# A hand-synchronised five-stage software pipeline over 32 batches for a two-layer gated cross-attention and expert block

A Trainium2 kernel in raw Bass, reviewed for correctness before it was run.

## The reference

~~~python
import numpy as np
import jax
import jax.numpy as jnp
def _softmax(x, axis=-1):
    return jax.nn.softmax(x, axis=axis)
def _gelu(x):
    return jax.nn.gelu(x, approximate=True)
def _silu(x):
    return jax.nn.silu(x)
def _sigmoid(x):
    return jax.nn.sigmoid(x)
def _layernorm(x, axis=-1, eps=1e-05):
    m = jnp.mean(x, axis=axis, keepdims=True)
    v = jnp.var(x, axis=axis, keepdims=True)
    return (x - m) / jnp.sqrt(v + eps)
def _scatter_add(tgt, idx, src, axis=0):
    return tgt.at[idx].add(src)
def _segment_sum(src, seg, n):
    return jax.ops.segment_sum(src, seg, n)
kernel_name = 'mk_flamingo_gated_d2_seqx_r4_d5ae61'
def setup_inputs(seed: int=0):
    np.random.seed(seed)
    _w = jnp.asarray
    def _rec_inputs():
        import jax
        import jax.numpy as jnp
        _rk = jax.random.key(seed)
        x = 7.22e-05 + 1 * jax.random.normal(jax.random.fold_in(_rk, 1), (32, 128, 256), jnp.float32)
        _lenS = 128 - jax.random.randint(jax.random.fold_in(_rk, 7), (32,), 0, max(1, 128 // 4) + 1, jnp.int32)
        _lenS2 = 128 - jax.random.randint(jax.random.fold_in(_rk, 8), (32,), 0, max(1, 128 // 4) + 1, jnp.int32)
        _ctx_1024P = jax.random.normal(jax.random.fold_in(_rk, 11), (32, 16, 256), jnp.float32)
        _ctx_1024c = jax.random.dirichlet(jax.random.fold_in(_rk, 511), 0.3 * jnp.ones((16,), jnp.float32), (32, 128))
        _ctx_1024t = jnp.einsum('bsk,bkd->bsd', _ctx_1024c, _ctx_1024P)
        _ctx_1024t = _ctx_1024t * jax.lax.rsqrt(jnp.mean(jnp.square(_ctx_1024t)) + 1e-12) * 0.953939
        ctx_1024 = 4.13588e-05 + 0.999923 * (_ctx_1024t + 0.3 * jax.random.normal(jax.random.fold_in(_rk, 611), (32, 128, 256), jnp.float32))
        _g = jax.random.normal(jax.random.fold_in(_rk, 9001), (2, 2), jnp.float32)
        _g = jnp.sign(_g) * jnp.maximum(jnp.abs(_g), 1.0) + (_g == 0) * 1.0
        g_xattn = _g[0]
        g_ffn = _g[1]
        return (x, ctx_1024, g_xattn, g_ffn)
    x, ctx_1024, g_xattn, g_ffn = _rec_inputs()
    def _L0_xattn_setup():
        import jax, jax.numpy as jnp
        import numpy as np
        THETA = 10000.0
        SCALE_BASE = 512.0
        GAMMA = 0.96875
        def _dup_interleave(x):
            return jnp.repeat(x, 2, axis=-1)
        def _xpos(x, offset, inverse_scale):
            L, d = (x.shape[-2], x.shape[-1])
            half = d // 2
            base = (jnp.arange(0, d, 2, dtype=x.dtype) + 0.4 * d) / (1.4 * d)
            pos = jnp.arange(offset, offset + L, dtype=x.dtype)
            scale = base[None, :] ** (pos[:, None] / SCALE_BASE)
            freqs = 1.0 / THETA ** (jnp.arange(half, dtype=x.dtype) / half)
            sin_in = pos[:, None] * freqs[None, :]
            if inverse_scale:
                scale = 1.0 / scale
            sin = _dup_interleave(jnp.sin(sin_in) * scale)
            cos = _dup_interleave(jnp.cos(sin_in) * scale)
            rot = jnp.stack((-x[..., 1::2], x[..., ::2]), axis=-1).reshape(x.shape)
            return x * cos + rot * sin
        def _decay_mask(L, gamma, dtype):
            u = jnp.arange(L, dtype=dtype)[:, None]
            v = jnp.arange(L, dtype=dtype)[None, :]
            return jnp.where(u >= v, gamma ** (u - v), jnp.zeros((), dtype))
        key = jax.random.key(seed)
        ks = jax.random.split(key, 6)
        B, L, E = (2, 1024, 256)
        query = jax.random.normal(ks[0], (B, L, E), jnp.float32)
        k_in = jax.random.normal(ks[1], (B, L, E), jnp.float32)
        value = jax.random.normal(ks[2], (B, L, E), jnp.float32)
        s = 1.0 / np.sqrt(E)
        Wq = jax.random.normal(ks[3], (E, E), jnp.float32) * s
        Wk = jax.random.normal(ks[4], (E, E), jnp.float32) * s
        Wv = jax.random.normal(ks[5], (E, E), jnp.float32) * s
        return {'query': query, 'key': k_in, 'value': value, 'Wq': Wq, 'Wk': Wk, 'Wv': Wv}
    _L0_xattn_all = _L0_xattn_setup()
    _L0_xattn_in = {k: v for k, v in _L0_xattn_all.items() if k in ('Wq', 'Wk', 'Wv')}
    del _L0_xattn_all
    def _L0_ffn_setup():
        import jax, jax.numpy as jnp
        import numpy as np
        IN_DIM = 256
        OUT_DIM = 256
        NUM_EXPERTS = 8
        TOP_K = 2
        key = jax.random.key(seed)
        ks = jax.random.split(key, 5)
        s = 1.0 / np.sqrt(IN_DIM)
        x = jax.random.normal(ks[0], (4, 512, IN_DIM), dtype=jnp.float32)
        Wg = jax.random.uniform(ks[1], (IN_DIM, NUM_EXPERTS), jnp.float32, -s, s)
        bg = jnp.zeros((NUM_EXPERTS,), jnp.float32)
        We = jax.random.uniform(ks[2], (NUM_EXPERTS, OUT_DIM, IN_DIM), jnp.float32, -s, s)
        be = jax.random.uniform(ks[3], (NUM_EXPERTS, OUT_DIM), jnp.float32, -s, s)
        return {'x': x, 'Wg': Wg, 'bg': bg, 'We': We, 'be': be}
    _L0_ffn_all = _L0_ffn_setup()
    _L0_ffn_in = {k: v for k, v in _L0_ffn_all.items() if k in ('Wg', 'bg', 'We', 'be')}
    del _L0_ffn_all
    def _L1_xattn_setup():
        import jax, jax.numpy as jnp
        import numpy as np
        D_MODEL = 256
        N_HEAD = 16
        HEAD_DIM = D_MODEL // N_HEAD
        key = jax.random.key(seed)
        ks = jax.random.split(key, 9)
        B, T = (2, 512)
        s = 0.02
        return {'k': jax.random.normal(ks[0], (B, T, D_MODEL), jnp.float32), 'q': jax.random.normal(ks[1], (B, T, D_MODEL), jnp.float32), 'v': jax.random.normal(ks[2], (B, T, D_MODEL), jnp.float32), 'Wk': jax.random.normal(ks[3], (D_MODEL, D_MODEL), jnp.float32) * s, 'bk': jnp.zeros((D_MODEL,), jnp.float32), 'Wq': jax.random.normal(ks[4], (D_MODEL, D_MODEL), jnp.float32) * s, 'bq': jnp.zeros((D_MODEL,), jnp.float32), 'Wc': jax.random.normal(ks[5], (D_MODEL, D_MODEL), jnp.float32) * s, 'bc': jnp.zeros((D_MODEL,), jnp.float32)}
    _L1_xattn_all = _L1_xattn_setup()
    _L1_xattn_in = {k: v for k, v in _L1_xattn_all.items() if k in ('Wk', 'bk', 'Wq', 'bq', 'Wc', 'bc')}
    del _L1_xattn_all
    def _L1_ffn_setup():
        import jax, jax.numpy as jnp
        import numpy as np
        N_HEADS = 16
        NUM_EXPERTS = 4
        TOP_K = 2
        D_MODEL = 256
        GATE_HID = 128
        key = jax.random.key(seed)
        ks = jax.random.split(key, 12)
        B, T, C, E = (2, 256, D_MODEL, NUM_EXPERTS)
        s = 1.0 / np.sqrt(C)
        return {'hidden_states': jax.random.normal(ks[0], (B, T, C), jnp.float32), 'Wq': jax.random.normal(ks[1], (E, C, C), jnp.float32) * s, 'bq': jnp.zeros((E, C), jnp.float32), 'Wk': jax.random.normal(ks[2], (E, C, C), jnp.float32) * s, 'bk': jnp.zeros((E, C), jnp.float32), 'Wv': jax.random.normal(ks[3], (E, C, C), jnp.float32) * s, 'bv': jnp.zeros((E, C), jnp.float32), 'Wg1': jax.random.normal(ks[4], (C, GATE_HID), jnp.float32) * s, 'bg1': jnp.zeros((GATE_HID,), jnp.float32), 'Wg2': jax.random.normal(ks[5], (GATE_HID, E), jnp.float32) / np.sqrt(GATE_HID), 'bg2': jnp.zeros((E,), jnp.float32), 'Wo': jax.random.normal(ks[6], (C, C), jnp.float32) * s, 'bo': jnp.zeros((C,), jnp.float32)}
    _L1_ffn_all = _L1_ffn_setup()
    _L1_ffn_in = {k: v for k, v in _L1_ffn_all.items() if k in ('Wq', 'bq', 'Wk', 'bk', 'Wv', 'bv', 'Wg1', 'bg1', 'Wg2', 'bg2', 'Wo', 'bo')}
    del _L1_ffn_all
    return {'x': x, 'ctx_1024': ctx_1024, 'g_xattn': g_xattn, 'g_ffn': g_ffn, 'L0_xattn_Wq': _L0_xattn_in['Wq'], 'L0_xattn_Wk': _L0_xattn_in['Wk'], 'L0_xattn_Wv': _L0_xattn_in['Wv'], 'L0_ffn_Wg': _L0_ffn_in['Wg'], 'L0_ffn_bg': _L0_ffn_in['bg'], 'L0_ffn_We': _L0_ffn_in['We'], 'L0_ffn_be': _L0_ffn_in['be'], 'L1_xattn_Wk': _L1_xattn_in['Wk'], 'L1_xattn_bk': _L1_xattn_in['bk'], 'L1_xattn_Wq': _L1_xattn_in['Wq'], 'L1_xattn_bq': _L1_xattn_in['bq'], 'L1_xattn_Wc': _L1_xattn_in['Wc'], 'L1_xattn_bc': _L1_xattn_in['bc'], 'L1_ffn_Wq': _L1_ffn_in['Wq'], 'L1_ffn_bq': _L1_ffn_in['bq'], 'L1_ffn_Wk': _L1_ffn_in['Wk'], 'L1_ffn_bk': _L1_ffn_in['bk'], 'L1_ffn_Wv': _L1_ffn_in['Wv'], 'L1_ffn_bv': _L1_ffn_in['bv'], 'L1_ffn_Wg1': _L1_ffn_in['Wg1'], 'L1_ffn_bg1': _L1_ffn_in['bg1'], 'L1_ffn_Wg2': _L1_ffn_in['Wg2'], 'L1_ffn_bg2': _L1_ffn_in['bg2'], 'L1_ffn_Wo': _L1_ffn_in['Wo'], 'L1_ffn_bo': _L1_ffn_in['bo']}
def reference(x, ctx_1024, g_xattn, g_ffn, L0_xattn_Wq, L0_xattn_Wk, L0_xattn_Wv, L0_ffn_Wg, L0_ffn_bg, L0_ffn_We, L0_ffn_be, L1_xattn_Wk, L1_xattn_bk, L1_xattn_Wq, L1_xattn_bq, L1_xattn_Wc, L1_xattn_bc, L1_ffn_Wq, L1_ffn_bq, L1_ffn_Wk, L1_ffn_bk, L1_ffn_Wv, L1_ffn_bv, L1_ffn_Wg1, L1_ffn_bg1, L1_ffn_Wg2, L1_ffn_bg2, L1_ffn_Wo, L1_ffn_bo):
    import jax
    import jax.numpy as jnp
    def _L0_xattn_ref(query, key, value, Wq, Wk, Wv):
        import jax, jax.numpy as jnp
        import numpy as np
        THETA = 10000.0
        SCALE_BASE = 512.0
        GAMMA = 0.96875
        def _dup_interleave(x):
            return jnp.repeat(x, 2, axis=-1)
        def _xpos(x, offset, inverse_scale):
            L, d = (x.shape[-2], x.shape[-1])
            half = d // 2
            base = (jnp.arange(0, d, 2, dtype=x.dtype) + 0.4 * d) / (1.4 * d)
            pos = jnp.arange(offset, offset + L, dtype=x.dtype)
            scale = base[None, :] ** (pos[:, None] / SCALE_BASE)
            freqs = 1.0 / THETA ** (jnp.arange(half, dtype=x.dtype) / half)
            sin_in = pos[:, None] * freqs[None, :]
            if inverse_scale:
                scale = 1.0 / scale
            sin = _dup_interleave(jnp.sin(sin_in) * scale)
            cos = _dup_interleave(jnp.cos(sin_in) * scale)
            rot = jnp.stack((-x[..., 1::2], x[..., ::2]), axis=-1).reshape(x.shape)
            return x * cos + rot * sin
        def _decay_mask(L, gamma, dtype):
            u = jnp.arange(L, dtype=dtype)[:, None]
            v = jnp.arange(L, dtype=dtype)[None, :]
            return jnp.where(u >= v, gamma ** (u - v), jnp.zeros((), dtype))
        q = jnp.einsum('ble,de->bld', query, Wq)
        k = jnp.einsum('ble,de->bld', key, Wk)
        v = jnp.einsum('ble,de->bld', value, Wv)
        q = _xpos(q, 0, False)
        k = _xpos(k, 0, True)
        L = q.shape[-2]
        mask = _decay_mask(L, jnp.asarray(GAMMA, q.dtype), q.dtype)
        retention = jnp.einsum('bqd,bkd->bqk', q, k) * mask[None, :, :]
        out = jnp.einsum('bqk,bkv->bqv', retention, v)
        return out
    def _L0_ffn_ref(x, Wg, bg, We, be):
        import jax, jax.numpy as jnp
        import numpy as np
        IN_DIM = 256
        OUT_DIM = 256
        NUM_EXPERTS = 8
        TOP_K = 2
        gate = jax.nn.softmax(x @ Wg + bg, axis=-1)
        topk_vals, topk_idx = jax.lax.top_k(gate, TOP_K)
        onehot = jax.nn.one_hot(topk_idx, NUM_EXPERTS, dtype=gate.dtype)
        gate_sparse = jnp.einsum('bsk,bske->bse', topk_vals, onehot)
        gate_sparse = gate_sparse / jnp.sum(gate_sparse, axis=-1, keepdims=True)
        y = jnp.einsum('bsi,eoi->bseo', x, We) + be[None, None, :, :].transpose(0, 1, 2, 3)
        out = jnp.einsum('bseo,bse->bso', y, gate_sparse)
        return out
    def _L1_xattn_ref(k, q, v, Wk, bk, Wq, bq, Wc, bc):
        import jax, jax.numpy as jnp
        import numpy as np
        D_MODEL = 256
        N_HEAD = 16
        HEAD_DIM = D_MODEL // N_HEAD
        B, T_v, C = v.shape
        T_q = q.shape[1]
        H, hd = (N_HEAD, C // N_HEAD)
        kp = k @ Wk.T + bk
        qp = q @ Wq.T + bq
        kh = kp.reshape(B, T_v, H, hd).transpose(0, 2, 1, 3)
        qh = qp.reshape(B, T_q, H, hd).transpose(0, 2, 1, 3)
        vh = v.reshape(B, T_v, H, hd).transpose(0, 2, 1, 3)
        scale = 1.0 / jnp.sqrt(jnp.asarray(hd, kh.dtype))
        att = jnp.einsum('bhqd,bhkd->bhqk', qh, kh) * scale
        att = jax.nn.softmax(att, axis=-1)
        y = jnp.einsum('bhqk,bhkd->bhqd', att, vh)
        y = y.transpose(0, 2, 1, 3).reshape(B, T_q, C)
        return y @ Wc.T + bc
    def _L1_ffn_ref(hidden_states, Wq, bq, Wk, bk, Wv, bv, Wg1, bg1, Wg2, bg2, Wo, bo):
        import jax, jax.numpy as jnp
        import numpy as np
        N_HEADS = 16
        NUM_EXPERTS = 4
        TOP_K = 2
        D_MODEL = 256
        GATE_HID = 128
        B, T, C = hidden_states.shape
        H = N_HEADS
        D = C // H
        pooled = hidden_states.mean(axis=1)
        logits = jax.nn.relu(pooled @ Wg1 + bg1) @ Wg2 + bg2
        vals, idx = jax.lax.top_k(logits, TOP_K)
        sm = jax.nn.softmax(vals, axis=-1)
        weights = jnp.zeros_like(logits).at[jnp.arange(B)[:, None], idx].set(sm)
        def moe_proj(W, b):
            Wc = jnp.einsum('be,ecd->bcd', weights, W)
            bc = weights @ b
            return jnp.einsum('btc,bcd->btd', hidden_states, Wc) + bc[:, None, :]
        q = moe_proj(Wq, bq).reshape(B, T, H, D)
        k = moe_proj(Wk, bk).reshape(B, T, H, D)
        v = moe_proj(Wv, bv).reshape(B, T, H, D)
        scores = jnp.einsum('bthd,bshd->bhts', q, k) / np.sqrt(D).astype(np.float32)
        attn = jax.nn.softmax(scores, axis=-1)
        out = jnp.einsum('bhts,bshd->bthd', attn, v).reshape(B, T, C)
        return out @ Wo + bo
    x = x + jnp.tanh(g_xattn[0]) * _L0_xattn_ref(_layernorm(x, axis=-1), ctx_1024, ctx_1024, L0_xattn_Wq, L0_xattn_Wk, L0_xattn_Wv)
    x = x + jnp.tanh(g_ffn[0]) * _L0_ffn_ref(_layernorm(x, axis=-1), L0_ffn_Wg, L0_ffn_bg, L0_ffn_We, L0_ffn_be)
    x = x + jnp.tanh(g_xattn[1]) * _L1_xattn_ref(ctx_1024, _layernorm(x, axis=-1), ctx_1024, L1_xattn_Wk, L1_xattn_bk, L1_xattn_Wq, L1_xattn_bq, L1_xattn_Wc, L1_xattn_bc)
    x = x + jnp.tanh(g_ffn[1]) * _L1_ffn_ref(_layernorm(x, axis=-1), L1_ffn_Wq, L1_ffn_bq, L1_ffn_Wk, L1_ffn_bk, L1_ffn_Wv, L1_ffn_bv, L1_ffn_Wg1, L1_ffn_bg1, L1_ffn_Wg2, L1_ffn_bg2, L1_ffn_Wo, L1_ffn_bo)
    return x
_drawn_inputs = setup_inputs
def setup_inputs(seed=0):
    import zlib
    import numpy as np
    out = dict(_drawn_inputs(seed))
    spreads = {'g_ffn': (-1.0, 0.6),
     'L0_ffn_bg': (0.0, 0.8),
     'L1_xattn_bk': (0.0, 0.8),
     'L1_xattn_bq': (0.0, 0.8),
     'L1_xattn_bc': (0.0, 0.8),
     'L1_ffn_bq': (0.0, 0.8),
     'L1_ffn_bk': (0.0, 0.8),
     'L1_ffn_bv': (0.0, 0.8),
     'L1_ffn_bg1': (0.0, 0.8),
     'L1_ffn_bg2': (0.0, 0.8),
     'L1_ffn_bo': (0.0, 0.8)}
    factors = {'L0_ffn_Wg': 8.0,
     'L0_ffn_We': 8.0,
     'L0_ffn_be': 8.0,
     'L1_xattn_Wk': 8.0,
     'L1_xattn_Wq': 8.0,
     'L1_xattn_Wc': 8.0,
     'L1_ffn_Wq': 8.0,
     'L1_ffn_Wk': 8.0,
     'L1_ffn_Wv': 8.0,
     'L1_ffn_Wg1': 8.0,
     'L1_ffn_Wg2': 8.0,
     'L1_ffn_Wo': 8.0}
    for name, (base, spread) in spreads.items():
        noise = np.random.default_rng([zlib.crc32(name.encode()), seed]).standard_normal(out[name].shape)
        drawn = base * np.exp(spread * noise) if base else spread * noise
        out[name] = jnp.asarray(drawn.astype(out[name].dtype))
    for name, factor in factors.items():
        out[name] = (out[name] * factor).astype(out[name].dtype)
    return out
~~~

## The kernel

A first version; none has passed the check yet.

The kernel computes the whole two-layer block in one launch. It splits each batch into stages a to e (retention, sparse experts, cross-attention, mixed projections, self-attention) and runs stage s on batch `t - LAG[s]`, so five batches are in flight. Each engine walks the same `ORDER` list in an unrolled warm-up, a `Fori` loop from 5 to 32 and an unrolled drain. One semaphore per event carries absolute counts, and the eight PSUM banks are handed from step to step by `take`. The attention biases are folded into residuals or channel-wise activations, and the attention softmax denominators come from a block of ones beside the values.

~~~python
import numpy as np
import concourse.bass as bass
from concourse import mybir
from contextlib import ExitStack
F32 = mybir.dt.float32
U32 = mybir.dt.uint32
ALU = mybir.AluOpType
ACT = mybir.ActivationFunctionType
AX = mybir.AxisListType
NB = 32
P = 128
D = 256
KT = D // P
H = 16
HD = D // H
NG = 4
GH = H // NG
E0 = 8
E1 = 4
GAMMA = 0.96875
EPS = 1e-5
SCALE = 1.0 / float(np.sqrt(HD))
NEG = -3.0e38
LAG = {"a": 0, "b": 1, "c": 2, "d": 3, "e": 4}
DEPTH = max(LAG.values())
ORDER = [
    "b_ln", "d_ln", "c_ln", "e_s0", "b_tr", "e_s1", "d_tr", "e_t0", "c_tr", "e_s2", "b_g", "e_t1", "e_v0",
    "e_s3", "d_h", "e_t2", "e_v1", "c_qk", "a_ln", "e_t3", "e_v2", "b_w", "d_lg", "e_v3",
    "a_tr", "e_z0", "b_be", "d_w", "e_z1", "c_s0", "b_m0", "d_c0", "a_qk", "c_s1", "e_yt", "c_t0", "b_m1", "d_c1",
    "c_s2", "a_v", "c_t1", "c_v0", "e_o", "c_s3", "a_tr2", "b_m2", "d_c2", "c_t2", "c_v1", "a_r", "c_t3", "c_v2",
    "d_qk", "b_m3", "c_v3", "c_z0", "d_v", "a_o", "c_z1", "c_yt", "c_o",
]
BANK = {
    "a_tr": "M0", "a_qk": "M0", "a_v": "M0", "a_tr2": "M0", "a_r": "M0", "a_o": "M0",
    "b_tr": "M1", "b_g": "M1", "b_w": "M1", "b_be": "M1", "b_m0": "M1", "b_m1": "M1", "b_m2": "M1", "b_m3": "M1",
    "c_tr": "TC", "c_qk": "SC", "c_z1": "SC", "c_yt": "TC", "c_o": "ZC", "c_v": "ZC",
    "d_tr": "M0", "d_h": "M0", "d_lg": "M0", "d_qk": "SE", "d_v": "TE",
    "e_z1": "SE", "e_yt": "TE", "e_o": "ZE", "e_v": "ZE",
}
for _g in range(NG):
    BANK[f"c_s{_g}"], BANK[f"e_s{_g}"] = "SC", "SE"
    BANK[f"c_t{_g}"], BANK[f"e_t{_g}"] = "TC", "TE"
TAKES = {s: (BANK["c_v"] if s[0] == "c" else BANK["e_v"]) if s[2:] == "v0" else BANK.get(s) for s in ORDER}
def before(bank, step, t):
    users = [s for s in ORDER if TAKES[s] == bank]
    at = users.index(step)
    for back in range(1, len(users) * (DEPTH + 2) + 1):
        user, turns = users[(at - back) % len(users)], (at - back) // len(users)
        batch = t - LAG[user[0]] + turns
        if not isinstance(t, int) or 0 <= batch < NB:
            return user, batch
    return None
WEIGHTS = [
    ("wq0", KT * D), ("wk0", KT * D), ("wv0", KT * D), ("we", KT * E0 * D), ("be", D), ("wgate", KT * P), ("bgate", E0),
    ("wq1", KT * D), ("wk1", KT * D), ("bq1", KT), ("bk1", KT), ("wc1", KT * D), ("bc1", D),
    ("wx", E1 * 3 * KT * D), ("bx", E1 * 3 * KT), ("wh", KT * P), ("bh", 1), ("wl", E0), ("bl", E0),
    ("wo", KT * D), ("bo", D), ("g", 4),
]
TABLES = [
    ("cos", 2 * D), ("sin", 2 * D), ("decay", P), ("ident", P), ("heads", E0), ("iota", E0), ("eps", 2),
]
def build(nc, x, ctx_in, weights, tables, out):
    with ExitStack() as stack:
        def sb(name, *shape, dt=F32):
            return stack.enter_context(nc.sbuf_tensor(name, [P, *shape], dt))
        wsum, tsum = sum(n for _, n in WEIGHTS), sum(n for _, n in TABLES)
        w_sb, t_sb = sb("w_sb", wsum), sb("t_sb", tsum)
        c = {}
        for tile, parts in ((w_sb, WEIGHTS), (t_sb, TABLES)):
            at = 0
            for name, n in parts:
                c[name] = tile[:, at:at + n]
                at += n
        wq0 = c["wq0"].rearrange("p (k n) -> p k n", k=KT)
        wk0 = c["wk0"].rearrange("p (k n) -> p k n", k=KT)
        wv0 = c["wv0"].rearrange("p (k n) -> p k n", k=KT)
        we = c["we"].rearrange("p (k n) -> p k n", k=KT)
        wgate = c["wgate"].rearrange("p (k n) -> p k n", k=KT)
        wq1 = c["wq1"].rearrange("p (k n) -> p k n", k=KT)
        wk1 = c["wk1"].rearrange("p (k n) -> p k n", k=KT)
        wc1 = c["wc1"].rearrange("p (k n) -> p k n", k=KT)
        wx = c["wx"].rearrange("p (e n) -> p e n", e=E1)
        bx = c["bx"].rearrange("p (e n) -> p e n", e=E1)
        wh = c["wh"].rearrange("p (k n) -> p k n", k=KT)
        wo = c["wo"].rearrange("p (k n) -> p k n", k=KT)
        ident = c["ident"]
        tg = sb("tg", 4)
        gbc, gbo = sb("gbc", D), sb("gbo", D)
        bq1s = sb("bq1s", KT)
        ones, carrier = sb("ones", P), sb("carrier", 1)
        a_x, a_ctx, a_xn = sb("a_x", D), sb("a_ctx", D), sb("a_xn", D)
        a_t, a_qk, a_qkt = sb("a_t", 2 * KT, P), sb("a_qk", 2 * D), sb("a_qkt", 2 * KT, P)
        a_c, a_s = sb("a_c", 2 * D), sb("a_s", 2 * D)
        a_v, a_ret = sb("a_v", D), sb("a_ret", P)
        b_x, b_xn, b_t = sb("b_x", D), sb("b_xn", D), sb("b_t", KT, P)
        b_wt, b_wtt, b_acc = sb("b_wt", P), sb("b_wtt", P), sb("b_acc", D)
        c_x, c_xb, c_xn, c_ctx, c_t = sb("c_x", D), sb("c_xb", D), sb("c_xn", D), sb("c_ctx", D), sb("c_t", 2 * KT, P)
        d_x, d_xn, d_t, d_pool = sb("d_x", D), sb("d_xn", D), sb("d_t", KT, P), sb("d_pool", KT)
        d_h, d_hb = sb("d_h", 1), sb("d_hb", P)
        d_wx, d_bx = sb("d_wx", 3, KT * D), sb("d_bx", 3 * KT)
        e_xb, e_out, e_bv = sb("e_xb", D), sb("e_out", D), sb("e_bv", KT)
        stats = {s: sb(f"{s}_stats", 6) for s in "abcd"}
        mv = {s: sb(f"{s}_mv", 2) for s in "abcd"}
        rstd = {s: sb(f"{s}_rstd", 2) for s in "abcd"}
        top = {s: {"lg": sb(f"{s}_lg", 8), "mx": sb(f"{s}_mx", 8), "ix": sb(f"{s}_ix", 8, dt=U32), "if": sb(f"{s}_if", 2),
                   "n": sb(f"{s}_n", 1), "e": sb(f"{s}_e", 1), "s": sb(f"{s}_s", 1), "r": sb(f"{s}_r", 2),
                   "w1": sb(f"{s}_w1", 8), "w2": sb(f"{s}_w2", 8), "w": sb(f"{s}_wts", 8)} for s in "bd"}
        qt = {s: sb(f"{s}_qt", KT, P) for s in "ce"}
        kt = {s: sb(f"{s}_kt", KT, P) for s in "ce"}
        kb = {s: sb(f"{s}_kb", KT, E0, P) for s in "ce"}
        v1 = {s: sb(f"{s}_v1", H, 2 * HD) for s in "ce"}
        mx = {s: sb(f"{s}_smx", H) for s in "ce"}
        sc = {s: sb(f"{s}_sc", 2, GH, P) for s in "ce"}
        pt = {s: sb(f"{s}_pt", 2, GH, P) for s in "ce"}
        z = {s: sb(f"{s}_z", NG, P) for s in "ce"}
        rz = {s: sb(f"{s}_rz", H) for s in "ce"}
        y = {s: sb(f"{s}_y", D) for s in "ce"}
        yt = {s: sb(f"{s}_yt", KT, P) for s in "ce"}
        bank = {n: stack.enter_context(nc.psum_tensor(n, [P, 512], F32)) for n in ("M0", "M1", "SC", "TC", "ZC", "SE", "TE", "ZE")}
        def psum(step):
            return bank[BANK[step[:3] if step[2] == "v" and step[0] in "ce" else step]][:, :]
        class Semaphores(dict):
            def __missing__(self, event):
                self[event] = stack.enter_context(nc.semaphore(event.replace(".", "_")))
                return self[event]
        sem = Semaphores()
        def wait(eng, event, count):
            if not isinstance(count, int) or count > 0:
                eng.wait_ge(sem[event], count)
        block = stack.enter_context(nc.Block())
        class Turn:
            def __init__(self, eng, t):
                self.eng, self.t, self.counts = eng, t, {}
            def count(self, per, n):
                if isinstance(self.t, int):
                    return self.t * per + n
                if (per, n) not in self.counts:
                    self.counts[per, n] = self.eng.snap(self.t * per + n)
                return self.counts[per, n]
            def done(self, event, stage):
                wait(self.eng, event, self.count(1, 1 - LAG[stage]))
            def last(self, event, stage):
                wait(self.eng, event, self.count(1, -LAG[stage]))
            def group_done(self, event, stage, g):
                wait(self.eng, event, self.count(NG, -NG * LAG[stage] + g + 1))
            def group_last(self, event, stage, g):
                wait(self.eng, event, self.count(NG, -NG * LAG[stage] + g + 1 - NG))
            def arrived(self, event, stage, each, more=1):
                wait(self.eng, event, self.count(each, (more - LAG[stage]) * each))
            def take(self, step):
                if isinstance(self.t, int):
                    found = before(TAKES[step], step, self.t)
                    if not found:
                        return
                    user, batch = found
                else:
                    users = [s for s in ORDER if TAKES[s] == TAKES[step]]
                    at = users.index(step)
                    user = users[at - 1]
                    batch = -LAG[user[0]] - (at == 0)
                s, kind = user[0], user[2]
                if user[2:] == "v0":
                    event, per, n = f"{s}_z0.free", 1, 1
                elif s in "ce" and kind in "st" and user[3].isdigit():
                    event, per, n = f"{s}_{kind}.free", NG, int(user[3]) + 1
                else:
                    event, per, n = f"{user}.free", 1, 1
                wait(self.eng, event, batch * per + n if isinstance(self.t, int) else self.count(per, batch * per + n))
        def run(eng, step_fn):
            def turn(t, steps):
                now = Turn(eng, t)
                for s in steps:
                    step_fn(now, s)
            for t in range(DEPTH + 1):
                turn(t, [s for s in ORDER if t >= LAG[s[0]]])
            with eng.Fori(DEPTH + 1, NB) as t:
                turn(t, ORDER)
            for t in range(NB, NB + DEPTH):
                turn(t, [s for s in ORDER if t - LAG[s[0]] < NB])
        x_rows = x.rearrange("b p d -> (b p) d")
        ctx_rows = ctx_in.rearrange("b p d -> (b p) d")
        out_rows = out.rearrange("b p d -> (b p) d")
        @block.sync
        def _(sp):
            sp.dma_start(t_sb[:, :], tables).then_inc(sem["loaded"], 16)
            sp.dma_start(w_sb[:, :], weights).then_inc(sem["loaded"], 16)
            def rows(b):
                return bass.ds(b * P, P)
            def step(now, s):
                if s == "a_ln":
                    now.last("a_o.free", "a")
                    now.last("a_tr.full", "a")
                    sp.dma_start(a_x[:, :], x_rows[rows(now.t), :]).then_inc(sem["a_loaded"], 16)
                    sp.dma_start(a_ctx[:, :], ctx_rows[rows(now.t), :]).then_inc(sem["a_loaded"], 16)
                if s == "c_ln":
                    now.last("c_tr.full", "c")
                    now.last("c_v1_done", "c")
                    sp.dma_start(c_ctx[:, :], ctx_rows[rows(now.t - LAG["c"]), :]).then_inc(sem["c_loaded"], 16)
                if s == "e_o":
                    now.done("e_o.free", "e")
                    sp.dma_start(out_rows[rows(now.t - LAG["e"]), :], e_out[:, :]).then_inc(sem["stored"], 16)
            run(sp, step)
            sp.wait_ge(sem["stored"], 16 * NB)
        @block.gpsimd
        def _(pool):
            pool.wait_ge(sem["setup_done"], 1)
            def rsqrt(now, s):
                now.done(f"{s}_mv_done", s)
                nc.gpsimd.tensor_tensor(rstd[s][:, 0:1], mv[s][:, 1:2], c["eps"][:, 0:1], ALU.add).then_inc(sem[f"{s}_vareps_done"], 1)
                now.done(f"{s}_vareps_done", s)
                now.last(f"{s}_xn_done", s)
                nc.gpsimd.tensor_tensor(rstd[s][:, 1:2], rstd[s][:, 0:1], c["eps"][:, 1:2], ALU.pow).then_inc(sem[f"{s}_rstd_done"], 1)
            def key_blocks(now, s, made_by, step):
                now.done(f"{step}.free", made_by)
                now.group_last(f"{s}_s.full", made_by, 3)
                for m in range(KT):
                    last = nc.gpsimd.tensor_tensor(
                        kb[s][:, m], kt[s][:, m].unsqueeze(1).broadcast_to([P, E0, P]),
                        c["heads"].unsqueeze(2).broadcast_to([P, E0, P]), ALU.mult)
                last.then_inc(sem[f"{s}_kb_done"], 1)
            def step(now, s):
                if s in ("a_ln", "b_ln", "c_ln", "d_ln"):
                    rsqrt(now, s[0])
                if s == "c_ln":
                    now.done("c_x_done", "c")
                    now.last("c_o.free", "c")
                    nc.gpsimd.tensor_tensor(c_xb[:, :], c_x[:, :], gbc[:, :], ALU.add).then_inc(sem["c_xb_done"], 1)
                if s == "c_tr":
                    now.arrived("c_loaded", "c", 16)
                    now.group_last("c_av", "c", 3)
                    nc.gpsimd.tensor_tensor(v1["c"][:, :, 0:HD], c_ctx[:, :].rearrange("p (h i) -> p h i", h=H),
                                            ones[:, 0:HD].unsqueeze(1).broadcast_to([P, H, HD]), ALU.mult).then_inc(sem["c_v1_done"], 1)
                if s == "a_qk":
                    now.done("a_qk.free", "a")
                    now.last("a_tr2.full", "a")
                    nc.gpsimd.tensor_tensor(a_qk[:, :], a_c[:, :], a_s[:, :], ALU.add).then_inc(sem["a_rotated"], 1)
                if s == "c_qk":
                    key_blocks(now, "c", "c", s)
                if s == "d_qk":
                    now.done("c_o.free", "d")
                    now.last("e_o.free", "d")
                    nc.gpsimd.tensor_tensor(e_xb[:, :], d_x[:, :], gbo[:, :], ALU.add).then_inc(sem["e_xb_done"], 1)
                    key_blocks(now, "e", "d", s)
            run(pool, step)
        @block.scalar
        def _(act):
            act.wait_ge(sem["loaded"], 32)
            nc.scalar.activation(tg[:, :], c["g"], ACT.Tanh).then_inc(sem["setup_g"], 1)
            def copy(dst, src):
                return nc.scalar.activation(dst, src, ACT.Copy)
            def weigh(now, s):
                now.done(f"{s}_two_done", s)
                nc.scalar.activation(top[s]["e"][:, :], top[s]["mx"][:, 1:2], ACT.Exp, bias=top[s]["n"][:, 0:1]).then_inc(sem[f"{s}_e_done"], 1)
            def exps(now, s, g):
                now.group_done(f"{s}_s.free", s, g)
                part = sc[s][:, g % 2]
                nc.scalar.activation(part, part, ACT.Exp).then_inc(sem[f"{s}_exp"], 1)
            def keep_probs(now, s, g):
                now.group_done(f"{s}_t.full", s, g)
                now.group_done(f"{s}_av", s, g - 2)
                ins = copy(pt[s][:, g % 2], psum(f"{s}_t{g}").rearrange("p (h q) -> p h q", h=GH))
                ins.then_inc(sem[f"{s}_t.free"], 1)
            def keep_weighted(now, s):
                now.group_done(f"{s}_av", s, 3)
                now.last(f"{s}_z1.full", s)
                copy(z[s][:, :, :], psum(f"{s}_v0").rearrange("p (g q) -> p g q", g=NG)).then_inc(sem[f"{s}_z0.free"], 1)
            def projections(now, step, s, bq, bk, stage):
                now.done(f"{step}.full", stage)
                src = psum(step).rearrange("p (m q) -> p m q", m=2 * KT)
                now.group_last(f"{s}_s.full", stage, 3)
                for m in range(KT):
                    last = nc.scalar.activation(qt[s][:, m], src[:, m], ACT.Identity, bias=bq[:, m:m + 1], scale=SCALE)
                last.then_inc(sem[f"{s}_qt_done"], 1)
                now.last(f"{s}_kb_done", stage)
                for m in range(KT):
                    last = nc.scalar.activation(kt[s][:, m], src[:, KT + m], ACT.Identity, bias=bk[:, m:m + 1])
                last.then_inc(sem[f"{step}.free"], 1)
            def step(now, s):
                if s == "a_tr":
                    now.done("a_tr.full", "a")
                    now.last("a_v.full", "a")
                    copy(a_t[:, :, :], psum(s).rearrange("p (m q) -> p m q", m=2 * KT)).then_inc(sem["a_tr.free"], 1)
                if s == "a_v":
                    now.done("a_v.full", "a")
                    now.last("a_o.full", "a")
                    copy(a_v[:, :], psum(s)[:, 0:D]).then_inc(sem["a_v.free"], 1)
                if s == "a_tr2":
                    now.done("a_tr2.full", "a")
                    now.last("a_r.full", "a")
                    copy(a_qkt[:, :, :], psum(s).rearrange("p (m q) -> p m q", m=2 * KT)).then_inc(sem["a_tr2.free"], 1)
                if s == "b_tr":
                    now.done("b_tr.full", "b")
                    now.last("b_m3.full", "b")
                    copy(b_t[:, :, :], psum(s)[:, 0:D].rearrange("p (m q) -> p m q", m=KT)).then_inc(sem["b_tr.free"], 1)
                if s == "b_g":
                    weigh(now, "b")
                if s == "b_w":
                    now.done("b_w.full", "b")
                    now.last("b_be.full", "b")
                    copy(b_wtt[:, :], psum(s)[:, 0:P]).then_inc(sem["b_w.free"], 1)
                if s == "c_tr":
                    now.done("c_tr.full", "c")
                    now.last("c_qk.full", "c")
                    copy(c_t[:, :, :], psum(s).rearrange("p (m q) -> p m q", m=2 * KT)).then_inc(sem["c_tr.free"], 1)
                if s == "c_qk":
                    projections(now, "c_qk", "c", bq1s, c["bk1"], "c")
                if s[0] in "ce" and s[2] == "s":
                    exps(now, s[0], int(s[3]))
                if s[0] in "ce" and s[2] == "t" and s[3].isdigit():
                    keep_probs(now, s[0], int(s[3]))
                if s in ("c_z0", "e_z0"):
                    keep_weighted(now, s[0])
                if s == "c_yt":
                    now.done("c_yt.full", "c")
                    now.last("c_o.full", "c")
                    copy(yt["c"][:, :, :], psum(s)[:, 0:D].rearrange("p (m q) -> p m q", m=KT)).then_inc(sem["c_yt.free"], 1)
                if s == "e_yt":
                    now.done("e_yt.full", "e")
                    now.last("e_o.full", "e")
                    now.done("e_bv_done", "e")
                    for m in range(KT):
                        last = nc.scalar.activation(yt["e"][:, m], psum(s)[:, m * P:(m + 1) * P], ACT.Identity,
                                                    bias=e_bv[:, m:m + 1])
                    last.then_inc(sem["e_yt.free"], 1)
                if s == "d_tr":
                    now.done("d_tr.full", "d")
                    now.last("d_v.full", "d")
                    now.last("d_h.full", "d")
                    for m in range(KT):
                        last = nc.scalar.activation(d_t[:, m], psum(s)[:, m * P:(m + 1) * P], ACT.Copy,
                                                    accum_out=d_pool[:, m:m + 1])
                    last.then_inc(sem["d_tr.free"], 1)
                if s == "d_lg":
                    weigh(now, "d")
                if s in ("d_c0", "d_c1", "d_c2"):
                    j = int(s[3])
                    now.done("d_w_done", "d")
                    now.last("d_v.full" if j == 2 else "d_qk.full", "d")
                    nc.scalar.activation(d_wx[:, j], wx[:, 0, j * KT * D:(j + 1) * KT * D], ACT.Copy,
                                         scale=top["d"]["w"][:, 0:1]).then_inc(sem[f"d_c{j}_first"], 1)
                if s == "d_qk":
                    now.done("d_bx_done", "d")
                    projections(now, "d_qk", "e", d_bx, d_bx[:, KT:2 * KT], "d")
                if s == "d_v":
                    now.done("d_v.full", "d")
                    now.group_last("e_av", "d", 3)
                    copy(v1["e"][:, :, 0:HD], psum(s)[:, 0:D].rearrange("p (h i) -> p h i", h=H)).then_inc(sem["d_v.free"], 1)
            run(act, step)
        @block.vector
        def _(dve):
            dve.wait_ge(sem["setup_g"], 1)
            dve.wait_ge(sem["loaded"], 32)
            nc.vector.tensor_scalar(gbc[:, :], c["bc1"], tg[:, 2:3], None, ALU.mult)
            nc.vector.tensor_scalar(gbo[:, :], c["bo"], tg[:, 3:4], None, ALU.mult)
            nc.vector.tensor_scalar(bq1s[:, :], c["bq1"], SCALE, None, ALU.mult)
            nc.vector.memset(ones[:, :], 1.0)
            nc.vector.memset(b_wt[:, :], 0.0)
            for s in "ce":
                nc.vector.memset(v1[s][:, :, HD:2 * HD], 1.0)
            nc.vector.memset(top["d"]["lg"][:, :], 0.0).then_inc(sem["setup_done"], 1)
            dve.wait_ge(sem["setup_done"], 1)
            def link(now, ins, event):
                ins.then_inc(sem[event], 1)
                now.done(event, event[0])
            def carry_waits():
                nc.vector.memset(carrier[:, :], 0.0)
            def stats_of(now, s, src):
                link(now, nc.vector.bn_stats(stats[s][:, :], src), f"{s}_stats_done")
                now.last(f"{s}_vareps_done", s)
                carry_waits()
                nc.vector.bn_aggr(mv[s][:, :], stats[s][:, :]).then_inc(sem[f"{s}_mv_done"], 1)
            def normalise(now, s, dst, src):
                now.done(f"{s}_rstd_done", s)
                now.last(f"{s}_tr.full", s)
                nc.vector.tensor_scalar(dst[:, :], src[:, :], mv[s][:, 0:1], rstd[s][:, 1:2], ALU.subtract,
                                        ALU.mult).then_inc(sem[f"{s}_xn_done"], 1)
            def rotate(now, step):
                now.done(f"{step}.full", "a")
                now.last("a_rotated", "a")
                src = psum(step)
                nc.vector.tensor_tensor(a_c[:, :], src[:, :], c["cos"], ALU.mult)
                pairs, out2, sin2 = (v.rearrange("p (i two) -> p i two", two=2) for v in (src[:, :], a_s[:, :], c["sin"]))
                nc.vector.tensor_tensor(out2[:, :, 0], pairs[:, :, 1], sin2[:, :, 0], ALU.mult)
                nc.vector.tensor_tensor(out2[:, :, 1], pairs[:, :, 0], sin2[:, :, 1], ALU.mult).then_inc(sem[f"{step}.free"], 1)
            def top_two(now, s, width, bias):
                step, it = {"b": "b_g", "d": "d_lg"}[s], top[s]
                now.done(f"{step}.full", s)
                ins = nc.vector.tensor_tensor(it["lg"][:, :], psum(step)[:, 0:8], bias, ALU.add)
                ins.then_inc(sem[f"{step}.free"], 1)
                now.done(f"{step}.free", s)
                now.last(f"{s}_e_done", s)
                carry_waits()
                link(now, nc.vector.max(it["mx"][:, :], it["lg"][:, :]), f"{s}_max_done")
                nc.vector.tensor_scalar(it["n"][:, :], it["mx"][:, 0:1], -1.0, None, ALU.mult).then_inc(sem[f"{s}_two_done"], 1)
                link(now, nc.vector.max_index(it["ix"][:, :], it["mx"][:, :], it["lg"][:, :]), f"{s}_ix_done")
                link(now, nc.vector.tensor_copy(it["if"][:, :], it["ix"][:, 0:2]), f"{s}_if_done")
            def weights_of(now, s, dst):
                it = top[s]
                now.done(f"{s}_e_done", s)
                link(now, nc.vector.tensor_scalar(it["s"][:, :], it["e"][:, :], 1.0, None, ALU.add), f"{s}_sum_done")
                link(now, nc.vector.reciprocal(it["r"][:, 0:1], it["s"][:, :]), f"{s}_first_done")
                link(now, nc.vector.tensor_tensor(it["r"][:, 1:2], it["r"][:, 0:1], it["e"][:, :], ALU.mult), f"{s}_second_done")
                nc.vector.tensor_scalar(it["w1"][:, :], c["iota"], it["if"][:, 0:1], it["r"][:, 0:1], ALU.is_equal, ALU.mult)
                link(now, nc.vector.tensor_scalar(it["w2"][:, :], c["iota"], it["if"][:, 1:2], it["r"][:, 1:2],
                                                  ALU.is_equal, ALU.mult), f"{s}_placed")
                return nc.vector.tensor_tensor(dst, it["w1"][:, :], it["w2"][:, :], ALU.add)
            def scores(now, s, g):
                now.group_done(f"{s}_s.full", s, g)
                src = psum(f"{s}_s{g}").rearrange("p (h k) -> p h k", h=GH)
                m = mx[s][:, GH * g:GH * g + GH]
                nc.vector.tensor_reduce(m, src, axis=AX.X, op=ALU.max).then_inc(sem[f"{s}_max"], 1)
                now.group_done(f"{s}_max", s, g)
                now.group_done(f"{s}_t.full", s, g - 2)
                nc.vector.tensor_tensor(sc[s][:, g % 2], src, m.unsqueeze(2).broadcast_to([P, GH, P]),
                                        ALU.subtract).then_inc(sem[f"{s}_s.free"], 1)
            def weighted(now, s):
                now.done(f"{s}_z1.full", s)
                heads = psum(f"{s}_z1").rearrange("p (h i) -> p h i", h=H)
                link(now, nc.vector.reciprocal(rz[s][:, :].unsqueeze(2), heads[:, :, HD:HD + 1]), f"{s}_rz_done")
                now.last(f"{s}_yt.full", s)
                nc.vector.tensor_tensor(y[s][:, :].rearrange("p (h i) -> p h i", h=H), heads[:, :, 0:HD],
                                        rz[s][:, :].unsqueeze(2).broadcast_to([P, H, HD]), ALU.mult).then_inc(sem[f"{s}_z1.free"], 1)
            def gated(now, s, dst, residual, gate):
                return nc.vector.scalar_tensor_tensor(dst[:, :], psum(s)[:, 0:D], tg[:, gate:gate + 1], residual[:, :],
                                                      ALU.mult, ALU.add)
            def step(now, s):
                if s == "a_ln":
                    now.arrived("a_loaded", "a", 32)
                    stats_of(now, "a", a_x[:, :])
                if s == "b_ln":
                    now.done("a_o.free", "b")
                    stats_of(now, "b", b_x[:, :])
                if s == "c_ln":
                    now.done("c_x_done", "c")
                    stats_of(now, "c", c_x[:, :])
                if s == "d_ln":
                    now.done("c_o.free", "d")
                    stats_of(now, "d", d_x[:, :])
                if s in ("a_tr", "b_tr", "c_tr", "d_tr"):
                    normalise(now, s[0], {"a": a_xn, "b": b_xn, "c": c_xn, "d": d_xn}[s[0]],
                              {"a": a_x, "b": b_x, "c": c_x, "d": d_x}[s[0]])
                if s == "a_qk":
                    rotate(now, s)
                if s == "a_r":
                    now.done("a_r.full", "a")
                    now.last("a_o.full", "a")
                    nc.vector.tensor_tensor(a_ret[:, :], psum(s)[:, 0:P], c["decay"], ALU.mult).then_inc(sem["a_r.free"], 1)
                if s == "a_o":
                    now.done("a_o.full", "a")
                    now.last("c_x_done", "a")
                    gated(now, s, b_x, a_x, 0).then_inc(sem["a_o.free"], 1)
                if s == "b_g":
                    top_two(now, "b", E0, c["bgate"])
                if s == "b_w":
                    now.last("b_w.full", "b")
                    weights_of(now, "b", b_wt[:, 0:8]).then_inc(sem["b_wt_done"], 1)
                if s == "b_be":
                    now.done("b_be.full", "b")
                    nc.vector.tensor_copy(b_acc[:, :], psum(s)[:, 0:D]).then_inc(sem["b_be.free"], 1)
                if s in ("b_m0", "b_m1", "b_m2", "b_m3"):
                    j = int(s[3])
                    now.done(f"{s}.full", "b")
                    now.done("b_be.free" if j == 0 else f"b_m{j - 1}.free", "b")
                    for i in range(2):
                        e = 2 * j + i
                        ins = nc.vector.scalar_tensor_tensor(b_acc[:, :], psum(s)[:, i * D:(i + 1) * D], b_wt[:, e:e + 1],
                                                             b_acc[:, :], ALU.mult, ALU.add)
                        if i == 0:
                            link(now, ins, f"b_half{j}")
                    ins.then_inc(sem[f"{s}.free"], 1)
                    if j == 3:
                        now.done("b_m3.free", "b")
                        now.last("c_xb_done", "b")
                        nc.vector.scalar_tensor_tensor(c_x[:, :], b_acc[:, :], tg[:, 1:2], b_x[:, :], ALU.mult,
                                                       ALU.add).then_inc(sem["c_x_done"], 1)
                if s[0] in "ce" and s[2] == "s":
                    scores(now, s[0], int(s[3]))
                if s in ("c_z1", "e_z1"):
                    weighted(now, s[0])
                if s == "c_o":
                    now.done("c_o.full", "c")
                    now.done("c_xb_done", "c")
                    now.last("e_xb_done", "c")
                    gated(now, s, d_x, c_xb, 2).then_inc(sem["c_o.free"], 1)
                if s == "e_o":
                    now.done("e_o.full", "e")
                    now.done("e_xb_done", "e")
                    now.arrived("stored", "e", 16, more=0)
                    gated(now, s, e_out, e_xb, 3).then_inc(sem["e_o.free"], 1)
                if s == "d_h":
                    now.done("d_h.full", "d")
                    ins = nc.vector.tensor_scalar(d_h[:, :], psum(s)[:, 0:1], 1.0 / P, c["bh"], ALU.mult, ALU.add)
                    ins.then_inc(sem["d_h.free"], 1)
                    now.done("d_h.free", "d")
                    now.last("d_lg.full", "d")
                    nc.vector.tensor_scalar(d_hb[:, :], ones[:, :], d_h[:, 0:1], 0.0, ALU.mult, ALU.max).then_inc(sem["d_hb_done"], 1)
                if s == "d_lg":
                    top_two(now, "d", E1, c["bl"])
                if s == "d_w":
                    now.last("d_c2_first", "d")
                    ins = weights_of(now, "d", top["d"]["w"][:, :])
                    ins.then_inc(sem["d_w_done"], 1)
                    now.done("d_w_done", "d")
                    now.last("d_qk.free", "d")
                    w = top["d"]["w"]
                    link(now, nc.vector.tensor_scalar(d_bx[:, :], bx[:, 0], w[:, 0:1], None, ALU.mult), "d_bx0")
                    for e in range(1, E1):
                        link(now, nc.vector.scalar_tensor_tensor(d_bx[:, :], bx[:, e], w[:, e:e + 1], d_bx[:, :], ALU.mult,
                                                                 ALU.add), f"d_bx{e}")
                    nc.vector.tensor_scalar(d_bx[:, 0:KT], d_bx[:, 0:KT], SCALE, None, ALU.mult).then_inc(sem["d_bx_done"], 1)
                if s in ("d_c0", "d_c1", "d_c2"):
                    j = int(s[3])
                    now.done(f"d_c{j}_first", "d")
                    w, n = top["d"]["w"], KT * D
                    for e in range(1, E1):
                        ins = nc.vector.scalar_tensor_tensor(d_wx[:, j], wx[:, e, j * n:(j + 1) * n], w[:, e:e + 1], d_wx[:, j],
                                                             ALU.mult, ALU.add)
                        if e < E1 - 1:
                            link(now, ins, f"d_c{j}_{e}")
                        else:
                            ins.then_inc(sem[f"d_c{j}_done"], 1)
                    if j == 2:
                        now.last("e_yt.free", "d")
                        nc.vector.tensor_copy(e_bv[:, :], d_bx[:, 2 * KT:3 * KT]).then_inc(sem["e_bv_done"], 1)
            run(dve, step)
        @block.tensor
        def _(pe):
            pe.wait_ge(sem["loaded"], 32)
            pe.wait_ge(sem["setup_done"], 1)
            def mm(dst, lhs, rhs, k=0, last=0):
                return nc.tensor.matmul(dst, lhs, rhs, start=k == 0, stop=k == last)
            def transposes(s, tiles):
                out = psum(s).rearrange("p (m q) -> p m q", m=2 * KT)
                for m, tile in enumerate(tiles):
                    ins = nc.tensor.transpose(out[:, m], tile, ident)
                return ins
            def halves(tile):
                return [tile[:, m * P:(m + 1) * P] for m in range(KT)]
            def by_tokens(s, lhs, rhs, n, at=0):
                for k in range(KT):
                    ins = mm(psum(s)[:, at:at + n], lhs[:, k], rhs[:, k], k, KT - 1)
                return ins
            def by_channels(s, at, w, rhs):
                for m in range(KT):
                    for k in range(KT):
                        ins = mm(psum(s)[:, (at + m) * P:(at + m + 1) * P], w[:, k, m * P:(m + 1) * P], rhs[:, k], k, KT - 1)
                return ins
            def attention(now, s, step):
                g = int(step[3])
                if step[2] == "s":
                    made_by = "d" if s == "e" else "c"
                    if g == 0:
                        now.done(f"{s}_qt_done", s)
                        now.done(f"{s}_kb_done", s)
                    m, at = g * GH // E0, g * GH % E0
                    mm(psum(step).rearrange("p (h k) -> p h k", h=GH), qt[s][:, m], kb[s][:, m, at:at + GH]).then_inc(sem[f"{s}_s.full"], 1)
                elif step[2] == "t":
                    now.group_done(f"{s}_exp", s, g)
                    transposes(step, [sc[s][:, g % 2, j] for j in range(GH)]).then_inc(sem[f"{s}_t.full"], 1)
                else:
                    now.group_done(f"{s}_t.free", s, g)
                    if g == 0:
                        now.done(f"{s}_v1_done" if s == "c" else "d_v.free", s)
                    for j in range(GH):
                        ins = nc.tensor.matmul(psum(step)[32 * j:32 * j + 32, g * P:(g + 1) * P], v1[s][:, GH * g + j],
                                               pt[s][:, g % 2, j], start=True, stop=True, tile_position=(0, 32 * j))
                    ins.then_inc(sem[f"{s}_av"], 1)
            def step(now, s):
                if TAKES[s] and not s.endswith("z0"):
                    now.take(s)
                heads = s[0] in "ce" and s[2] in "stv" and s[3].isdigit()
                full = sem[f"{s}.full"] if TAKES[s] and not heads else None
                if s == "a_tr":
                    now.done("a_xn_done", "a")
                    transposes(s, halves(a_xn) + halves(a_ctx)).then_inc(full, 1)
                if s == "a_qk":
                    now.done("a_tr.free", "a")
                    by_tokens(s, a_t[:, 0:KT], wq0, D)
                    by_tokens(s, a_t[:, KT:2 * KT], wk0, D, at=D).then_inc(full, 1)
                if s == "a_v":
                    by_tokens(s, a_t[:, KT:2 * KT], wv0, D).then_inc(full, 1)
                if s == "a_tr2":
                    now.done("a_rotated", "a")
                    transposes(s, halves(a_qk[:, 0:D]) + halves(a_qk[:, D:2 * D])).then_inc(full, 1)
                if s == "a_r":
                    now.done("a_tr2.free", "a")
                    for k in range(KT):
                        ins = mm(psum(s)[:, 0:P], a_qkt[:, KT + k], a_qkt[:, k], k, KT - 1)
                    ins.then_inc(full, 1)
                if s == "a_o":
                    now.done("a_r.free", "a")
                    mm(psum(s)[:, 0:D], a_ret[:, :], a_v[:, :]).then_inc(full, 1)
                if s == "b_tr":
                    now.done("b_xn_done", "b")
                    transposes(s, halves(b_xn)).then_inc(full, 1)
                if s == "b_g":
                    now.done("b_tr.free", "b")
                    by_tokens(s, b_t, wgate, P).then_inc(full, 1)
                if s == "b_w":
                    now.done("b_wt_done", "b")
                    nc.tensor.transpose(psum(s)[:, 0:P], b_wt[:, :], ident).then_inc(full, 1)
                if s == "b_be":
                    now.done("b_w.free", "b")
                    mm(psum(s)[:, 0:D], b_wtt[:, :], c["be"]).then_inc(full, 1)
                if s in ("b_m0", "b_m1", "b_m2", "b_m3"):
                    j = int(s[3])
                    by_tokens(s, b_t, we[:, :, 2 * j * D:2 * (j + 1) * D], 2 * D).then_inc(full, 1)
                if s == "c_tr":
                    now.done("c_xn_done", "c")
                    now.arrived("c_loaded", "c", 16)
                    transposes(s, halves(c_xn) + halves(c_ctx)).then_inc(full, 1)
                if s == "c_qk":
                    now.done("c_tr.free", "c")
                    by_channels(s, 0, wq1, c_t[:, 0:KT])
                    by_channels(s, KT, wk1, c_t[:, KT:2 * KT]).then_inc(full, 1)
                if s == "d_tr":
                    now.done("d_xn_done", "d")
                    transposes(s, halves(d_xn)).then_inc(full, 1)
                if s == "d_h":
                    now.done("d_tr.free", "d")
                    for k in range(KT):
                        ins = mm(psum(s)[:, 0:1], wh[:, k], d_pool[:, k:k + 1], k, KT - 1)
                    ins.then_inc(full, 1)
                if s == "d_lg":
                    now.done("d_hb_done", "d")
                    mm(psum(s)[:, 0:8], d_hb[:, :], c["wl"]).then_inc(full, 1)
                if s == "d_qk":
                    now.done("d_c0_done", "d")
                    by_channels(s, 0, d_wx[:, 0].rearrange("p (k n) -> p k n", k=KT), d_t)
                    now.done("d_c1_done", "d")
                    by_channels(s, KT, d_wx[:, 1].rearrange("p (k n) -> p k n", k=KT), d_t).then_inc(full, 1)
                if s == "d_v":
                    now.done("d_c2_done", "d")
                    by_tokens(s, d_t, d_wx[:, 2].rearrange("p (k n) -> p k n", k=KT), D).then_inc(full, 1)
                if heads:
                    attention(now, s[0], s)
                if s in ("c_z1", "e_z1"):
                    now.done(f"{s[0]}_z0.free", s[0])
                    transposes(s, [z[s[0]][:, g] for g in range(NG)]).then_inc(full, 1)
                if s in ("c_yt", "e_yt"):
                    now.done(f"{s[0]}_z1.free", s[0])
                    transposes(s, halves(y[s[0]])).then_inc(full, 1)
                if s in ("c_o", "e_o"):
                    now.done(f"{s[0]}_yt.free", s[0])
                    by_tokens(s, yt[s[0]], wc1 if s[0] == "c" else wo, D).then_inc(full, 1)
            run(pe, step)
def shape_tables():
    f = np.float32
    base = (np.arange(0, D, 2, dtype=f) + f(0.4 * D)) / f(1.4 * D)
    pos = np.arange(P, dtype=f)
    scale = base[None, :] ** (pos[:, None] / f(512.0))
    freqs = f(1.0) / f(10000.0) ** (np.arange(D // 2, dtype=f) / f(D // 2))
    angle = pos[:, None] * freqs[None, :]
    sign = np.tile(np.array([-1.0, 1.0], f), D // 2)
    def twice(a):
        return np.repeat(a, 2, axis=1).astype(f)
    u, v = np.arange(P)[None, :], np.arange(P)[:, None]
    decay = np.where(u >= v, f(GAMMA) ** np.maximum(u - v, 0).astype(f), f(0))
    heads = (np.arange(P)[:, None] // HD == np.arange(E0)[None, :])
    rows = {
        "cos": np.concatenate([twice(np.cos(angle) * s) for s in (scale, f(1) / scale)], axis=1),
        "sin": np.concatenate([twice(np.sin(angle) * s) * sign for s in (scale, f(1) / scale)], axis=1),
        "decay": decay, "ident": np.eye(P), "heads": heads, "iota": np.tile(np.arange(E0), (P, 1)),
        "eps": np.tile(np.array([EPS, -0.5]), (P, 1)),
    }
    return np.concatenate([rows[name].astype(f).reshape(P, n) for name, n in TABLES], axis=1)
def laid_out(i):
    def tiles(w):
        return w.reshape(KT, P, -1).transpose(1, 0, 2).reshape(P, -1)
    def everywhere(v, n=None):
        v = v.reshape(1, -1)
        return np.broadcast_to(v, (P, v.shape[1]))
    def columns(v):
        return v.reshape(KT, P).T
    def wider(w, rows, cols, fill=0.0):
        out = np.full((rows, cols), fill, np.float32)
        out[:w.shape[0], :w.shape[1]] = w
        return out
    mixed = np.stack([i["L1_ffn_Wq"], i["L1_ffn_Wk"], i["L1_ffn_Wv"]], axis=1).reshape(E1, 3, KT, P, D)
    mixed_b = np.stack([i["L1_ffn_bq"], i["L1_ffn_bk"], i["L1_ffn_bv"]], axis=1).reshape(E1, 3, KT, P)
    gates = np.stack([i["g_xattn"][0], i["g_ffn"][0], i["g_xattn"][1], i["g_ffn"][1]])
    parts = {
        "wq0": tiles(i["L0_xattn_Wq"].T),
        "wk0": tiles(i["L0_xattn_Wk"].T), "wv0": tiles(i["L0_xattn_Wv"].T),
        "we": tiles(i["L0_ffn_We"].transpose(2, 0, 1).reshape(D, E0 * D)),
        "be": wider(i["L0_ffn_be"], P, D), "wgate": tiles(wider(i["L0_ffn_Wg"], D, P)), "bgate": everywhere(i["L0_ffn_bg"]),
        "wq1": tiles(i["L1_xattn_Wq"].T), "wk1": tiles(i["L1_xattn_Wk"].T), "bq1": columns(i["L1_xattn_bq"]),
        "bk1": columns(i["L1_xattn_bk"]), "wc1": tiles(i["L1_xattn_Wc"].T), "bc1": everywhere(i["L1_xattn_bc"]),
        "wx": mixed.transpose(3, 0, 1, 2, 4).reshape(P, -1), "bx": mixed_b.transpose(3, 0, 1, 2).reshape(P, -1),
        "wh": tiles(i["L1_ffn_Wg1"]), "bh": i["L1_ffn_bg1"].reshape(P, 1), "wl": wider(i["L1_ffn_Wg2"], P, E0),
        "bl": everywhere(wider(i["L1_ffn_bg2"].reshape(1, E1), 1, E0, NEG)), "wo": tiles(i["L1_ffn_Wo"]),
        "bo": everywhere(i["L1_ffn_bo"]), "g": everywhere(gates),
    }
    return np.ascontiguousarray(np.concatenate([parts[name].reshape(P, n) for name, n in WEIGHTS], axis=1))
def kernel(**inputs):
    import concourse.bacc as bacc
    from concourse.bass_utils import run_bass_kernel_spmd
    i = {name: np.asarray(a) for name, a in inputs.items()}
    arrays = {"x": np.ascontiguousarray(i["x"]), "ctx": np.ascontiguousarray(i["ctx_1024"]), "weights": laid_out(i),
              "tables": shape_tables()}
    nc = bacc.Bacc("TRN2", target_bir_lowering=False, num_devices=1)
    aps = [nc.dram_tensor(name, a.shape, F32, kind="ExternalInput").ap() for name, a in arrays.items()]
    out = nc.dram_tensor("out", (NB, P, D), F32, kind="ExternalOutput").ap()
    build(nc, *aps, out)
    result = run_bass_kernel_spmd(nc, [arrays], core_ids=[0])
    return result.results[0]["out"]
~~~

## The check

The check is the build for the chip, then a run in the instruction-level simulator with its race detector on. The run must end, and the outputs must be finite and agree with the reference within bounds. The ways it can end:

A. it passes
B. a data race: two accesses to the same memory (SBUF, PSUM or DRAM) that nothing orders, a PSUM bank conflict among them
C. a semaphore race: a wait that different increments can meet, or an increment or clear that is not ordered with a wait and can change what the wait sees
D. deadlock or hang: instructions wait on each other for ever, whether the build finds the cycle, the simulator stops, or the run times out
E. NaN or inf turns up in an output or on the way
F. wrong values: finite, but they differ from the reference by more than the check allows
G. a read of memory that was never written or still holds another tile's data, or an access out of bounds
H. the build refuses the kernel: no space, an operand or instruction that the hardware rules do not allow, or a check of the builder such as low-precision accumulation
I. the chip stops the program with an error

## The review, before the run

**PSUM banks.** `take` makes PE wait for the previous user's `.free` before each bank's next first write.
- M0 runs `d_tr, d_h, d_lg, a_tr, a_qk, a_v, a_tr2, a_r, a_o`. At loop turn t, `d_tr` waits for `a_o.free >= t`, which is batch t-1.
- SE runs `e_s0..3, e_z1, d_qk`. `e_s0` waits for `d_qk.free >= t-3`, which is batch t-4.
- `c_v0` takes ZC after `c_o.free`. `c_o` takes it after `c_z0.free`, and ACT reads only after `group_done("c_av", ..., 3)`.
- Each step has one reading engine, and `.free` sits on its last read. In the drain, `before` skips batches of 32 and above, so at t=33 `d_tr` waits on `d_lg` batch 29. That is correct.

**Cross-stage buffers.**
- `b_x`: `b_m3` (batch t-1) reads it before `a_o` (batch t) overwrites it. `now.last("c_x_done", "a")` asks for t, which `b_m3` reaches this turn.
- `c_x`: `last("c_xb_done", "b")` asks for t-1, met by Pool's `c_ln`.
- `d_x`: `last("e_xb_done", "c")` asks for t-2, met at `d_qk`.
- `e_xb`, `e_bv`, `qt["e"]`, `kb["e"]` and `v1["e"]` are written late in the turn, after the e steps that read the old values. Each has a `last` or `group_last`; for example 4t-12 for `e_s.full`.

**Two-slot buffers.** `sc` waits for `t.full` of g-2, and `pt` for `av` of g-2. At g=0 this is 4·batch-1, the previous batch's g=2, which used the same slot.

**Same-engine reads.** DVE chains wait on their own increments through `link`. `b_wt` reaches `b_m0` through PE's wait on `b_wt_done`. `mv` reaches `normalise` through Pool's `rstd_done`. `carrier` is rewritten only after a self-wait.

**DMA.**
- `a_x`/`a_ctx` reload after `a_o.free` and `a_tr.full`. `c_ctx` reloads after `c_tr.full` and `c_v1_done`.
- `e_out` waits for `stored >= 16(t-4)`.
- `a_loaded` needs all 32 increments per batch, and the next pair is not issued until its waiter has passed. Every other counter has a single incrementing engine.

**Deadlock.** Every same-turn wait points to an earlier `ORDER` entry or, in the same step, to another engine or to an earlier instruction of its own engine, without a cycle. The tight ones hold: `e_t2` needs `e_v0`, which is earlier; `c_t3` needs `c_v1`, also earlier; `e_o` precedes `d_qk`. SP's `e_o` wait follows that turn's loads.

**Accumulation.** Groups in one bank finish before the next `start`. The four `tile_position` matmuls write disjoint quadrants and never accumulate. This fits the zero-region rule on the Trainium skill's page "PSUM — Partial Sum Buffer".

**Layouts.**
- `decay` is key by query, matching `a_r`. The sine sign table gives -x[odd] in even places.
- `heads` masks 16 channels for each of eight heads per half. `z` transposes to head-major blocks of 32, with denominators at column 16.
- Query biases carry `SCALE`. The value bias is added after normalisation, where probabilities sum to one.
- Padding is sound: zero rows in `be`, -3e38 logits that stay finite, and `b_wt` cleared at setup.

**Numerics.** Everything is fp32 and scores are max-subtracted. A top-two flip among 4096 tokens needs a gap near 1e-5, roughly a two per cent risk.

**Space and operands.** Weights take 15161 floats, about 61 KB per partition; the total is near 150 KB. PSUM is exactly eight banks. DVE never takes two PSUM tensors, and Pool never touches PSUM. `bn_stats` sees 256 elements.

**Least trusted.** The builder's resources deserve the least trust. `Semaphores.__missing__` creates 150 semaphores. The Trainium skill's overview gives 256 per core, but the reserve is not shown. They also enter the stack after `nc.Block()`, so they are released before it. DVE holds about 20 snapped counts in the loop: six at per=1, twelve at per=4 and two for DMA. Pool's `ALU.pow` and ACT's `Copy` with a pointer `scale` or `accum_out` are the operand forms most open to refusal. No line shows any of these failing.

Chances: A 0.61, B 0.08, C 0.04, D 0.04, E 0.02, F 0.05, G 0.02, H 0.13, I 0.01.

Forecast: A

## The result

The version passed the check.

## Why

The pass is the one run shown; everything below is the code reading that agrees with it.

**PSUM hand-over.** `now.take(s)` makes PE wait on the previous user's `.free`, which sits on that user's last read. M0 is the busiest bank. In the loop, `d_tr` waits for `a_o.free >= t`, which is batch t-1. The symbolic branch of `take` assumes that the previous turn ran every step. That holds at t=5, because the warm-up turn t=4 already runs all of `ORDER`. In the drain the integer branch uses `before`, and `0 <= batch < NB` skips steps that do not run. Without that test, t=33 would wait for `a_o` of batch 32, which never happens, and would hang (not run).

**Buffers shared by two stages.** `b_x` is read by the last instruction of `b_m3` and rewritten by `a_o`. In `ORDER`, `b_m3` stands before `a_o`, and `now.last("c_x_done", "a")` asks for t, which `b_m3` has reached by then. With `a_o` listed first, the vector engine would wait at `a_o` for an increment that only its own later `b_m3` can make (not run).

**Two-slot buffers.** `keep_probs` waits on `now.group_done(f"{s}_av", s, g - 2)`. At g=0 the count is 4·batch-1, the previous batch's third group, which used the same slot. `ORDER` lists `e_v0` before `e_t2`. With `e_v0` and `e_v1` both moved behind `e_t3`, PE would wait at `e_t3` for ACT to free `e_t2`. ACT would meanwhile wait for the later `e_v0`, and neither would move (not run).

**Same-engine chains.** Vector results go to the next vector instruction through `link`, through another wait on the vector engine's own increment (as on `c_max` in `scores`), or through a wait on another engine that followed them. `bq1s` is written by the vector engine at setup, and ACT never waits on `setup_done`. One order comes from PE, which waits on `setup_done` before it can raise `c_qk.full`. Dropping that PE wait would still leave another: PE's `c_tr` waits for `c_xn_done`, which the vector engine raises after its own wait on `setup_done`, and `c_qk` follows `c_tr.free` (not run).

**Semaphores.** `a_loaded` rises twice per batch and the waiter asks for the full 32. The next pair is issued only after `a_o.free`, so no increment overtakes the wait. `c_loaded` has two waiters, and the next load waits for an event from each, `c_tr.full` and `c_v1_done`.

**Accumulation.** `by_channels` runs k inside m, so one sum closes before the next `start`. With the loops swapped, the later `start` would clear the first sum's written-bits, and its second matmul would overwrite instead of add, by the zero-region rule on the Trainium skill's page "PSUM — Partial Sum Buffer". The four `tile_position` matmuls write separate quadrants and never accumulate.

**Layout.** `a_r` yields key by query, and `decay` is built with keys on partitions. `z1` holds 16 blocks of 32, so `heads[:, :, HD:HD + 1]` is the denominator.

**Not settled.** No version with a wait removed is shown, so the evidence does not say which waits are strictly needed. The margin to the bounds, behaviour on other inputs, and how close the loop comes to a register limit are not shown.

## On a chip

A simulator pass leaves open the real timing of five unsynchronised engines, which the code answers only through its semaphores, and the rounding of the transcendental and `pow` steps. The Trainium skill's page "ScalarE: Activation LUTs" gives measured `exp` errors of up to 165 ULP for inputs in [1,2), while this kernel's `exp` inputs are at most zero; how the simulator's `exp`, or the `ALU.pow` on Pool, compares with the chip is not shown.

## The review in hindsight

The forecast was right. The step that decided it was pairing shared buffers and banks with their waits and then checking the count against the position in `ORDER`, as in "`b_m3` (batch t-1) reads it before `a_o` (batch t) overwrites it". The drain example, `d_tr` at t=33 waiting on `d_lg` of batch 29, is also correct.

Two places were thinner than they look. "Every same-turn wait points to an earlier `ORDER` entry" is a claim about all waits, yet only a handful of cases follow. The "roughly a two per cent risk" of a top-two flip has no calculation behind it, and it does not ask whether one flipped token would exceed the bounds.

The 0.13 for a builder refusal rested on operand forms and on resources that no printed line could close. The count of 150 semaphores is exact; the build accepted the rest.

## What to carry to other kernels

In a software pipeline with absolute counts, check three turns by number: the first loop trip, a middle one and a drain turn where some stages are absent. For each buffer shared by two stages, find the wait that guards the overwrite and confirm that its increment stands earlier in the engines' common order, in the same turn or a previous one. Where several sums share a PSUM bank and quadrant, see that each closes before the next `start`.
